# A change to a kernel

A Trainium2 kernel in raw Bass. Each change is traced through the code before it is run; then its result is given, and at the end why.

## The inputs

From the reference program:

~~~python
kernel_name = 'mk_flamingo_gated_d1_seqx_r8_75d11d'
~~~

The reference program's inputs, by name, type and shape:

~~~text
x: float32 [4, 512, 128]
ctx_1024: float32 [4, 77, 128]
mask_BxS2_bk0: bool [4, 77]
g_xattn: float32 [1]
g_ffn: float32 [1]
L0_xattn_W_Q: float32 [128, 128]
L0_xattn_b_Q: float32 [128]
L0_xattn_W_K: float32 [128, 128]
L0_xattn_b_K: float32 [128]
L0_xattn_W_V: float32 [128, 128]
L0_xattn_b_V: float32 [128]
L0_xattn_W_O: float32 [128, 128]
L0_xattn_b_O: float32 [128]
L0_ffn_Wr: float32 [128, 8]
L0_ffn_Wg: float32 [8, 128, 64]
L0_ffn_Wu: float32 [8, 128, 64]
L0_ffn_Wd: float32 [8, 64, 128]
L0_ffn_Sg: float32 [128, 128]
L0_ffn_Su: float32 [128, 128]
L0_ffn_Sd: float32 [128, 128]
L0_ffn_expert_bias: float32 [8]
~~~

## The kernel

This version passes the check below. Parts that the changes do not touch are left out, as marked.

~~~python
from contextlib import ExitStack
import concourse.bass as bass
from concourse import mybir
F32 = mybir.dt.float32
F32R = mybir.dt.float32r
U8 = mybir.dt.uint8
ALU = mybir.AluOpType
ACT = mybir.ActivationFunctionType
AX = mybir.AxisListType
P = 128
B = 4
S = 512
D = 128
NT = S // P
H = 16
DH = D // H
LK = 77
G = 4
HG = H // G
GR = HG * DH
TERMS = 3
KR = TERMS * GR
MR = 2 * H
GK = HG * LK
HALF = 2 * GK
NC = 5
CH = 2 * NC
GS = 436
E = 8
# ... lines 30 to 33 left out
EPS = 1e-5
QB = 3
PR = 4
HR = 4
# ... lines 38 to 44 stand in the diff
def kx_parts(half, c):
    parts = []
    if P * c < GK:
        parts.append((2 * half, 2 * half * GS + P * c))
    if P * c + chunk_rows(c) > GK:
        parts.append((2 * half + 1, 2 * half * GS + P + P * c))
# ... lines 51 to 83 stand in the diff
        order += [("mx", b, n) for b, n in max_due(step)]
        for stage in ("mt", "k"):
            order += [(stage, b) for b in due(stage, step)]
        order += [("vr", b, i) for b, i in repeats_due(step)]
# ... lines 88 to 93 stand in the diff
def build(nc, x, ctx, mask, mask_t, g_att, g_ffn, w_q, b_q, b_qx, w_k, b_k, w_v, b_v, w_o, b_o,
          w_r, w_g, w_u, w_d, s_g, s_u, s_d, e_bias, out):
    with ExitStack() as stack:
        def sb(name, shape, dt=F32):
            return stack.enter_context(nc.sbuf_tensor(name, shape, dt))
        def ps(name):
            return stack.enter_context(nc.psum_tensor(name, [P, 512], F32))
        def sem(name):
            return stack.enter_context(nc.semaphore(name))
# ... lines 103 to 106 left out
        WQ = sb("WQ", [D, D]); WK = sb("WK", [D, D]); WV = sb("WV", [D, D]); WO = sb("WO", [D, D])
        BQ = sb("BQ", [D, 1]); BV = sb("BV", [D, 1]); BO = sb("BO", [P, D])
        BK = sb("BK", [KR, G]); BQX = sb("BQX", [KR, G])
        GATES = sb("GATES", [P, 2]); TG = sb("TG", [P, 2])
        WR = sb("WR", [D, E]); EB = sb("EB", [P, E])
# ... lines 112 to 118 stand in the diff
        BVB = sb("BVB", [D, P])
        BIAS = sb("BIAS", [P, D])
        SEL = sb("SEL", [LK, 3, LK])
        VER = sb("VER", [P, NC, B])
        BD = sb("BD", [P, NC, H // 2, DH])
        MK = sb("MK", [KR, HG])
# ... lines 125 to 136 left out
        ST1 = sb("ST1", [P, B, NT, 6]); MV1 = sb("MV1", [P, B, NT, 2])
        VE1 = sb("VE1", [P, B, NT]); RS1 = sb("RS1", [P, B, NT])
        XN = sb("XN", [P, 2, NT, D]); XNT = sb("XNT", [D, 2, S])
        QH = sb("QH", [D, 2, S], F32R); QL = sb("QL", [D, 2, S], F32R)
        QX = sb("QX", [KR + MR, QB, G, S], F32R)
        KF = sb("KF", [KR, 2, G, LK]); KS = sb("KS", [KR, 2, G, LK], F32R)
        KX = sb("KX", [KR + MR, QB, G * GS], F32R)
# ... lines 144 to 150 stand in the diff
        ST2 = sb("ST2", [P, B, NT, 6]); MV2 = sb("MV2", [P, B, NT, 2])
        VE2 = sb("VE2", [P, B, NT]); RS2 = sb("RS2", [P, B, NT])
        XN2 = sb("XN2", [P, NT, D])
        X2H = sb("X2H", [D, B, S], F32R); X2L = sb("X2L", [D, B, S], F32R)
        WQX = PROB[:, 0, 0:TERMS * D].rearrange("p (g j r) -> p g j r", g=G, j=TERMS)
# ... lines 156 to 160 left out
        RA = sb("RA", [P, B, NT, E]); RB = sb("RB", [P, B, NT, E]); RW = sb("RW", [P, B, NT, E])
        RHL = sb("RHL", [P, B, NT, RR], F32R)
# ... lines 163 to 182 stand in the diff
        dve = sem("dve")
        prep = sem("prep")
        var1_ready = sem("var1_ready"); xn_ready = sem("xn_ready"); ql_ready = sem("ql_ready")
        ct_ready = sem("ct_ready"); cv_ready = sem("cv_ready"); ks_ready = sem("ks_ready"); ver_ready = sem("ver_ready"); den_ready = sem("den_ready")
        mhl_ready = sem("mhl_ready")
        bias_ready = sem("bias_ready")
        drained = sem("drained")
        at_ready = sem("at_ready"); x1_ready = sem("x1_ready"); var2_ready = sem("var2_ready")
        xn2_ready = sem("xn2_ready"); x2l_ready = sem("x2l_ready"); lg_ready = sem("lg_ready")
        dm_ready = sem("dm_ready"); rhl_ready = sem("rhl_ready")
# ... lines 193 to 199 stand in the diff
        filled = sem("filled")
        t1_done = sem("t1_done"); q_done = sem("q_done"); bo_done = sem("bo_done")
        s_done = sem("s_done"); pv_done = sem("pv_done");
        o_done = sem("o_done"); t2_done = sem("t2_done"); lg_done = sem("lg_done");
        gate_done = sem("gate_done"); rw_done = sem("rw_done"); y_chunk = sem("y_chunk"); y_done = sem("y_done")
        last_hidden = sem("last_hidden")
        PREP_MK, PREP_MI, PREP_TILE, PREP_SELE0, PREP_SEL, PREP_SELE, PREP_RV, PREP_AI, PREP_WO, PREP_BVB = range(1, 11)
        CT_READY = [1, 2, 3, 3]
        CONST_ID, CONST_RHL, CONST_PAD, CONST_BD, CONST_RANK = 1, 2, 3, 5, 6
        Q0_BANK = [sring[0], sring[1], acc[0], acc[1]]
# ... lines 210 to 217 left out
        def _(sp):
# ... lines 219 to 222 left out
            sp.dma_start(WV[:], w_v).then_inc(d_wv, 16)
            sp.dma_start(BQ[:], col(b_q)).then_inc(d_bq1, 16)
            sp.dma_start(X[:, 2], tok(x, 2)).then_inc(d_x[2], 16)
            sp.dma_start(X[:, 3], tok(x, 3)).then_inc(d_x[3], 16)
            sp.dma_start(GATES[:, 0:1], on_all(g_att, P)).then_inc(d_gate, 16)
            sp.dma_start(GATES[:, 1:2], on_all(g_ffn, P)).then_inc(d_gate, 16)
            def send_q(b):
                if b >= QB:
                    sp.wait_ge(s_done, CH * (b - QB + 1))
                sp.wait_ge(qh_ready, b)
                for term, src in enumerate((QH, QH, QL)):
                    if src is QL:
                        sp.wait_ge(ql_ready, b)
                    for g in range(G):
# ... lines 237 to 249 stand in the diff
            sp.dma_start(WGU[:, 1, EC * P:], s_u).then_inc(d_ffn, 16)
            sp.dma_start(WD[:, 0:EC, :], w_d.rearrange("(c e) f d -> (e f) c d", c=EC)).then_inc(d_ffn, 16)
            sp.dma_start(WD[:, EC, :], s_d).then_inc(d_ffn, 16)
            sp.dma_start(WR[:], w_r).then_inc(d_ffn, 16)
            sp.dma_start(WO[:], w_o).then_inc(d_att, 16)
            sp.dma_start(BV[:], col(b_v)).then_inc(d_att, 16)
            sp.dma_start(BO[:], on_all(b_o, P)).then_inc(d_att, 16)
            sp.dma_start(EB[:], on_all(e_bias, P)).then_inc(d_att, 16)
            send_q(1)
# ... lines 259 to 266 stand in the diff
            for half in range(2):
                tiles = slice(NT // 2 * half, NT // 2 * (half + 1))
                sp.wait_ge(out_ready, B + half)
                sp.dma_start(tok(out, B - 1)[:, tiles], OUT[:, (B - 1) % 2, tiles]).then_inc(d_out[B - 1], 16)
            for b in range(B):
                sp.wait_ge(d_out[b], 32 if b == B - 1 else 16)
        @block.gpsimd
        def _(pool):
            steps = [0]
            def step(ins):
                steps[0] += 1
                ins.then_inc(pool_step, 1)
                pool.wait_ge(pool_step, steps[0])
            step(pool.memset(ID[:], 0.0))
            pool.affine_select(out=ID[:], in_=ID[:], compare_op=ALU.not_equal, fill=1.0, base=0,
# ... lines 282 to 295 stand in the diff
                step(pool.tensor_scalar(AI[:, b, 0], ID[0:LK, 0:LK], VC[:, b:b + 1], None, ALU.mult))
                step(pool.tensor_scalar(SPREAD[:, b], INV[:, b], RV[:, b:b + 1], None, ALU.mult))
                pool.tensor_tensor(AI[:, b, 0], AI[:, b, 0], SPREAD[:, b], ALU.add).then_inc(mix_ready, 1)
# ... lines 299 to 303 left out
            pool.affine_select(out=BD[:], in_=BD[:], compare_op=ALU.is_ge, fill=0.0, base=LK - 1,
                               pattern=[[-P, NC], [LK, H // 2], [0, DH]], channel_multiplier=-1).then_inc(const_ready, 2)
            for e in range(E):
                last = pool.memset(RANK[:, e:e + 1], float(E - e))
# ... lines 308 to 315 stand in the diff
                pool.tensor_tensor(XR[:, b], X[:, b], BIAS[:].unsqueeze(1).to_broadcast([P, NT, D]), ALU.add).then_inc(xb_ready, 1)
            def denominators(b):
                if b == 0:
                    pool.wait_ge(ver_ready, 1)
                if b >= QB:
                    pool.wait_ge(pv_done, CH * (b - QB + 1))
                pool.tensor_tensor(VBD[:, b % QB].rearrange("p c a (t n) -> p c (a t) n", t=2)[:, :, 1:3], BD[:].rearrange("p c h d -> p c (h d)").unsqueeze(2).to_broadcast([P, NC, 2, D // 2]),
                                   VER[:, :, b:b + 1].unsqueeze(3).to_broadcast([P, NC, 2, D // 2]), ALU.mult).then_inc(den_ready, 1)
            def ffn_weights(part):
                pool.wait_ge(s_done, FFN_WEIGHTS[part])
# ... lines 326 to 329 left out
                elif part == 1:
                    pool.wait_ge(wffn_ready, 2)
                    pool.tensor_tensor(WRX[:, 1], WR[:], WRX[:, 0].bitcast(F32), ALU.subtract).then_inc(wffn_ready, 1)
                    pool.tensor_tensor(WGUL[:], WGU[:], WGUH[:].bitcast(F32), ALU.subtract).then_inc(wffn_ready, 1)
# ... lines 334 to 359 stand in the diff
                for b in due("pick", now):
                    pool.wait_ge(dm_ready, b + 1)
                    pool.tensor_tensor(EX[:, b], EULER[:], DM[:, b], ALU.pow).then_inc(ex_ready, 1)
        @block.scalar
        def _(act):
            nc.scalar.preload_act_table_set("natural_log_exp_and_others")
            act.dma_start(MASK8[:], mask.rearrange("(o b) k -> o b k", o=1).to_broadcast([LK, B, LK])).then_inc(d_mask, 16)
            act.dma_start(MASKT[:], mask_t).then_inc(d_mask, 16)
            act.dma_start(CTX[:], ctx.rearrange("b k d -> k b d")).then_inc(d_ctx, 16)
            act.dma_start(WQ[:], w_q).then_inc(d_wq, 16)
            act.dma_start(WK[:], w_k).then_inc(d_wk, 16)
            for term in range(TERMS):
# ... lines 372 to 377 stand in the diff
            repeated(WKX[:], WK).then_inc(wqx_ready, 1)
            def xnt(b):
                act.wait_ge(t1_done, b + 1)
                if b == 2:
# ... lines 382 to 393 stand in the diff
            def context(pair):
                act.wait_ge(ct_done, pair + 2)
                pairs = slice(2 * pair, 2 * pair + 2)
                both = post[:, 0:4 * LK].rearrange("p (b a k) -> p b a k", b=2, a=2)
                act.activation(CTV[:, pairs].rearrange("p b (r k) -> p b r k", r=3),
                               both[:, :, 1].unsqueeze(2).to_broadcast([D, 2, 3, LK]), ACT.Copy).then_inc(cv_ready, 1)
                if pair == 0:
                    act.activation(CTK[:, 1], both[:, 1, 0], ACT.Copy).then_inc(ct_ready, 1)
                else:
                    act.activation(CTK[:, pairs], both[:, :, 0], ACT.Copy).then_inc(ct_ready, 1)
                    act.activation(VER[:].rearrange("p c b -> p (c b)"), post[:, 4 * LK:4 * LK + NC * B], ACT.Copy).then_inc(ver_ready, 1)
            def first_queries(g):
                act.wait_ge(q0_done, g + 1)
                act.activation(QX[0:KR, 0, g], Q0_BANK[g][0:KR, :], ACT.Identity, bias=BQX[:, g:g + 1]).then_inc(q0h_ready, 1)
            def indicator(s):
                act.activation(KX[KR:KR + MR, s].rearrange("p (g c) -> p g c", g=G)[:, :, 0:GK]
                               .rearrange("p g (h k) -> p g h k", h=HG),
                               MI[KR:KR + MR, :].rearrange("p (g h) -> p g h", g=G).unsqueeze(3).to_broadcast([MR, G, HG, LK]),
                               ACT.Copy).then_inc(ind_ready, 1)
            def kx(b, heads=range(HG)):
                act.wait_ge(ks_ready, b + 1)
                if b >= QB:
                    act.wait_ge(s_done, CH * (b - QB + 1))
                for h in heads:
                    act.activation(KX[0:KR, b % QB].rearrange("p (g c) -> p g c", g=G)[:, :, LK * h:LK * h + LK],
                                   KS[:, b % 2].bitcast(F32), ACT.Copy, scale=MK[:, h:h + 1]).then_inc(kx_ready, 1)
            def exp(n):
                rows = chunk_rows(n % NC)
                act.wait_ge(s_done, n + 1)
                if n >= PR:
                    act.wait_ge(pv_done, n - PR + 1)
                act.activation(PROB[0:rows, n % PR], sring[n % 2][0:rows, :], ACT.Exp, scale=DH ** -0.5).then_inc(exp_ready, 1)
            def inverse(b, half):
                n = 2 * b + half
                num, den = (slice(0, 64), slice(64, P)) if half == 0 else (slice(64, P), slice(0, 64))
                act.wait_ge(pv_done, NC * (n + 1))
                act.activation(LD[num], acc[n % 2][den, :], ACT.Ln).then_inc(ln_ready, 1)
                act.wait_ge(ln_ready, n + 1)
                if n >= 2:
                    act.wait_ge(at_ready, n - 1)
                act.activation(RD[num], LD[num], ACT.Exp, scale=-1.0).then_inc(rd_ready, 1)
# ... lines 435 to 444 stand in the diff
            first_queries(3)
# ... lines 446 to 466 stand in the diff
                    act.wait_ge(drained, DRAIN[("up", n - 2)] + 1)
                act.activation(SL[:, n % 2], sring[n % 2][:], ACT.Silu).then_inc(silu_ready, 1)
            for now in range(CHUNKS + FFN):
                if now < CHUNKS:
                    exp(now)
                else:
                    silu(now - CHUNKS)
# ... lines 474 to 485 stand in the diff
                for b in due("x2h", now):
                    x2h(b)
        @block.vector
        def _(v):
            steps = [0]
            def step(ins):
                steps[0] += 1
                ins.then_inc(dve, 1)
                v.wait_ge(dve, steps[0])
# ... lines 495 to 507 left out
            def ln1_stats(b):
                v.wait_ge(d_x[b], 16)
                stats(X, ST1, MV1, b, var1_ready)
            def ln1_apply(b):
                v.wait_ge(rs1_ready, b + 1)
                if b >= 2:
                    v.wait_ge(t1_done, b - 1)
                for t in range(NT):
                    v.tensor_scalar(XN[:, b % 2, t], X[:, b, t], MV1[:, b, t, 0:1], RS1[:, b, t:t + 1],
                                    ALU.subtract, ALU.mult).then_inc(xn_ready, 1)
            def ql(b):
                v.wait_ge(q_done, b)
# ... lines 520 to 526 stand in the diff
                v.scalar_tensor_tensor(QX[lo, 0, g], Q0_BANK[g][lo, :], BQX[lo, g:g + 1], QX[lo, 0, g].bitcast(F32),
# ... lines 528 to 534 stand in the diff
                                BK[:].unsqueeze(2).to_broadcast([KR, G, LK]), ALU.add).then_inc(drained, 1)
                v.wait_ge(drained, DRAIN[("k", b)] + 1)
                if b >= 2:
                    v.wait_ge(kx_ready, HG * (b - 1))
                step(v.tensor_copy(KS[:, b % 2], KF[:, b % 2]))
                lo = slice(GR, 2 * GR)
                v.tensor_tensor(KS[lo, b % 2], KF[lo, b % 2], KS[lo, b % 2].bitcast(F32), ALU.subtract).then_inc(ks_ready, 1)
            def keys_vr(b, i):
                bank = full(("vr", b, i))
                first, last = 4 * i, min(4 * i + 4, NC)
                if i == 0 and b >= QB:
                    v.wait_ge(pv_done, CH * (b - QB + 1))
                v.tensor_tensor(VBD[:, b % QB, first:last].rearrange("p c a (t n) -> p c (a t) n", t=2)[:, :, 0:4:3],
                                bank[:, 0:(last - first) * D].rearrange("p (c a n) -> p c a n", a=2, n=D // 2),
                                BD[:, first:last].rearrange("p c h d -> p c (h d)").unsqueeze(2).to_broadcast([P, last - first, 2, D // 2]),
                                ALU.mult).then_inc(drained, 1)
            def maximum(b, n):
                bank = full(("mx", b, n))
                t, j = max_unit(b, n)
                h0, h1 = MAXJ[j]
                v.tensor_reduce(MX[:, b, t, h0:h1], bank[:, 0:(h1 - h0) * LK].rearrange("p (h k) -> p h k", k=LK), AX.X, ALU.max).then_inc(drained, 1)
            def split_max(b):
                v.wait_ge(drained, DRAIN[("mx", b, 3 * NT - 1)] + 1)
                mx = MX[:, b].rearrange("p t (g r) -> p (t g) r", g=G)
                hl = MHL[:, b].rearrange("p t g m r -> p (t g) m r")
                step(v.tensor_scalar(hl[:, :, 0, :], mx, -1.0, None, ALU.mult))
# ... lines 561 to 573 stand in the diff
            def routing_rows(b):
                v.tensor_tensor(RWT[:, b].rearrange("p (t n) -> p t n", t=NT), full(("rt", b))[:, 0:P].unsqueeze(1).to_broadcast([P, NT, P]),
                                TILE[:].unsqueeze(2).to_broadcast([P, NT, P]), ALU.mult).then_inc(drained, 1)
            def normalise(b, half):
# ... lines 578 to 582 left out
                v.tensor_tensor(AT[num], acc[n % 2][num, :], RD[num], ALU.mult).then_inc(at_ready, 1)
            def last_normalise(part):
                n = 2 * B - 1
                num, den, toks = slice(64, P), slice(0, 64), slice(S // 2 * part, S // 2 * (part + 1))
# ... lines 587 to 595 left out
            def residual(b):
# ... lines 597 to 608 left out
            def x2l(b):
# ... lines 610 to 615 left out
            def pick(b, k, logits):
# ... lines 617 to 624 left out
            def first_pick(b):
# ... lines 626 to 645 left out
            def finish_rows(b):
# ... lines 647 to 649 left out
                bank = y_bank[b % 2]
                v.tensor_tensor(OUT[:, b % 2].rearrange("p t d -> p (t d)"), bank[:], XR[:, b].rearrange("p t d -> p (t d)"), ALU.add).then_inc(out_ready, 1)
            def first_keys(h):
                v.wait_ge(ks_ready, 1)
                v.tensor_scalar(KX[0:KR, 0].rearrange("p (g c) -> p g c", g=G)[:, :, LK * h:LK * h + LK],
                                KS[:, 0].bitcast(F32), MK[:, h:h + 1], None, ALU.mult).then_inc(kx_ready, 1)
            v.wait_ge(const_ready, CONST_ID)
            v.tensor_reduce(MK[:], ID[0:KR, 0:KR].rearrange("p (j h d) -> p h j d", j=TERMS, h=HG), AX.XY, ALU.add).then_inc(prep, 1)
            v.tensor_reduce(MI[KR:KR + MR].rearrange("p (g h) -> p g h", g=G), ID[KR:KR + MR, KR:KR + MR].rearrange("p (g j h) -> p g h j", g=G, j=2), AX.X, ALU.add).then_inc(prep, 1)
            v.tensor_reduce(TILE[:], ID[:].rearrange("p (t r) -> p t r", t=NT), AX.X, ALU.add).then_inc(prep, 1)
            v.tensor_reduce(SELE0[:], ID[:].rearrange("p (t j e) -> p e t j", t=NT, j=4)[:, :, :, 0:2], AX.XY, ALU.add).then_inc(prep, 1)
            v.tensor_copy(SEL[:], ID[0:LK, 0:LK].unsqueeze(1).to_broadcast([LK, 3, LK])).then_inc(prep, 1)
            v.wait_ge(prep, PREP_SELE0)
            v.tensor_copy(SELE[:], SELE0[:].unsqueeze(2).to_broadcast([P, E, FE])).then_inc(prep, 1)
            ln1_stats(0)
            v.wait_ge(d_mask, 32)
# ... lines 666 to 700 stand in the diff
                bank = full(("up", n))
                if n < HR:
# ... lines 703 to 708 left out
                if n == FFN - 1:
                    for at in (slice(0, S // 2), slice(S // 2, S)):
                        v.tensor_tensor(HID[:, n % HR, at], SL[:, n % 2, at], bank[:, at], ALU.mult).then_inc(last_hidden, 1)
                elif c == FC - 1:
                    v.tensor_tensor(HID[:, n % HR], SL[:, n % 2], bank[:], ALU.mult).then_inc(drained, 1)
# ... lines 714 to 769 left out
            for half in range(2):
                v.wait_ge(y_done, B + half)
                tiles = slice(NT // 2 * half, NT // 2 * (half + 1))
                v.tensor_tensor(OUT[:, (B - 1) % 2, tiles], (y_bank[(B - 1) % 2], post)[half][:].rearrange("p (t d) -> p t d", t=NT)[:, tiles],
                                XR[:, B - 1, tiles], ALU.add).then_inc(out_ready, 1)
        @block.tensor
# ... lines 776 to 800 stand in the diff
                pe.matmul(post[:, 0:LK], CTX[:, 0], AI[:, 0, 0], start=True, stop=True).then_inc(ct_done, 1)
            def context(pair):
# ... lines 803 to 805 left out
                for b in (2 * pair, 2 * pair + 1):
                    at = 2 * LK * (b - 2 * pair)
                    last = pe.matmul(post[:, at:at + 2 * LK], CTX[:, b], AI[:, b].rearrange("p a k -> p (a k)"), start=True, stop=True)
                if pair == 1:
                    for c in range(NC):
                        at = P * c % LK
                        last = pe.matmul(post[:, 4 * LK + B * c:4 * LK + B * c + B], SEL[:].rearrange("p a k -> p (a k)")[:, at:at + P], VE[:],
# ... lines 813 to 816 left out
            def keys_k(b):
                bank = drained_bank(("k", b))
                pe.wait_ge(ct_ready, CT_READY[b])
                for g in range(G):
                    last = pe.matmul(bank[0:KR, LK * g:LK * g + LK], WKX[:, g].rearrange("p a r -> p (a r)"), CTK[:, b],
                                     start=True, stop=True)
                last.then_inc(filled, 1)
            def keys_vr(b, i):
                bank = drained_bank(("vr", b, i))
                pe.wait_ge(cv_ready, b // 2 + 1)
                for c in range(4 * i, min(4 * i + 4, NC)):
                    at = P * c % LK
                    last = pe.matmul(bank[:, D * (c - 4 * i):D * (c - 4 * i + 1)], CTV[:, b, at:at + P], WV[:], start=True, stop=True)
                last.then_inc(filled, 1)
            def maximum(b, n):
                bank = drained_bank(("mx", b, n))
# ... lines 833 to 835 left out
                while h < h1:
                    g, end = h // HG, min(h1, (h // HG + 1) * HG)
                    at = GS * g + LK * (h - HG * g)
# ... lines 839 to 842 left out
            def max_rows(b):
                bank = drained_bank(("mt", b))
                pe.wait_ge(mhl_ready, b + 1)
                pe.transpose(bank[:, 0:P], MHL[:, b].rearrange("p t g m r -> p (t g m r)").bitcast(F32), ID[:]).then_inc(filled, 1)
# ... lines 847 to 857 left out
            def weigh(n):
                b, i = n // CH, n % CH
# ... lines 860 to 863 left out
                if i == 0:
                    pe.wait_ge(den_ready, b + 1)
                    pe.wait_ge(drained, DRAIN[("vr", b, 0)] + 1)
                if i == NC - 1:
                    pe.wait_ge(drained, DRAIN[("vr", b, 1)] + 1)
                pe.wait_ge(exp_ready, n + 1)
                last = pe.matmul(acc[(2 * b + half) % 2][:], VBD[0:rows, b % QB, c, half], PROB[0:rows, n % PR],
                                 start=(c == 0), stop=(c == NC - 1))
# ... lines 872 to 877 stand in the diff
                last.then_inc(o_done, 1)
            def t2(b):
                pe.wait_ge(xn2_ready, NT * (b + 1))
                for t in range(NT):
                    last = pe.transpose(post[:, P * t:P * t + P], XN2[:, t], ID[:])
                last.then_inc(t2_done, 1)
            def logits(b):
# ... lines 885 to 887 left out
                for t in range(NT):
                    toks = slice(P * t, P * t + P)
                    at = 2 * E * t
# ... lines 891 to 893 left out
            def routing_rows(b):
                pe.wait_ge(rhl_ready, b + 1)
                bank = drained_bank(("rt", b))
                pe.transpose(bank[:, 0:P], RHL[:, b].rearrange("p t r -> p (t r)").bitcast(F32), ID[:]).then_inc(filled, 1)
            def split_product(bank, w, c, b, done):
                at = slice(P * c, P * c + P)
# ... lines 900 to 902 left out
            def gate_up(n):
# ... lines 904 to 910 left out
                if c < EC:
# ... lines 912 to 916 left out
                    pe.wait_ge(drained, DRAIN[("rt", b)] + 1)
                    pe.matmul(rw_bank[:], SELE[:, 2 * c:2 * c + 2].rearrange("p e f -> p (e f)"), RWT[:, b], start=True, stop=True).then_inc(rw_done, 1)
            def down(n):
                b, k = n // FC, n % FC
                b, c = ffn_chunk(n)
                bank = y_bank[b % 2]
                if n < FFN - 1:
# ... lines 924 to 929 stand in the diff
                    pe.wait_ge(lg_ready, B)
                first, final = ((0,), (NT - 1,)) if b < B - 1 else ((0, NT // 2), (NT // 2 - 1, NT - 1))
                if k == 0 and b >= 2:
                    pe.wait_ge(out_ready, b - 1)
                for t in range(NT):
                    if n == FFN - 1 and t % (NT // 2) == 0:
                        pe.wait_ge(last_hidden, t // (NT // 2) + 1)
                    if b == B - 1 and t == NT // 2:
                        bank = post
                    last = pe.matmul(bank[:, D * t:D * t + D], HID[:, n % HR, P * t:P * t + P], WDG[:, c],
# ... lines 940 to 942 left out
                last.then_inc(y_done if k == FC - 1 else y_chunk, 1)
            pe.wait_ge(const_ready, CONST_ID)
            spin(acc[1], 17)
            t1(0)
            first_context()
            spin(acc[1], 2)
            pe.wait_ge(wqx_ready, 2)
            pe.wait_ge(xnt_ready, 1)
            first_queries(0)
            keys_k(0)
            for g in range(1, G):
                first_queries(g)
            pe.wait_ge(mix_ready, 1)
            context(0)
            pe.wait_ge(kx_ready, HG)
            for n in range(3 * NT):
# ... lines 959 to 989 stand in the diff
                        pe.wait_ge(wffn_ready, 4)
                    gate_up(now - CHUNKS)
                for b, n in max_due(now):
                    if n == 0:
                        pe.wait_ge(kx_ready, HG * (b + 1))
                        pe.wait_ge(d_q[b], 16 * TERMS * G)
                    maximum(b, n)
                for b in due("t1", now):
                    t1(b)
                for b in due("q", now):
                    q(b)
                for _ in due("bo", now):
# ... lines 1002 to 1047 left out
~~~

## The check

Each version is built for the chip and then run in the instruction-level simulator with its race detector on. The run must end, and the outputs must be finite and agree with the reference within bounds. A version can fail by a data race, a semaphore race, a deadlock, NaN or inf, wrong values, a read of memory that it has not written, or a refusal by the build. The simulator fills memory that was never written with NaN and refuses most reads of bytes that still belong to an earlier tile. The race detector takes semaphore waits and drains, with what follows from them, as order. Queue order serves between TensorE's matmuls and transposes, except in the row-tile case below; on another engine it does not order a compute instruction's write after an earlier compute instruction's read, whatever the distance. It also counts as data races, when nothing orders them, two engines on one PSUM bank and 32-partition quadrant, reads included; two matmuls from different row tiles of one tiling mode into one bank and quadrant; and two Pool instructions in which different Q7 cores both read or both write the same 16 partitions, the cores being counted from each operand's start partition. A wait on an engine's compute instruction covers its earlier compute instructions. Most reads of SBUF or PSUM bytes last written under another tensor's name are refused, padding included.

## Change 1, to the kernel above

~~~diff
--- before.py
+++ after.py
@@ -38,7 +38,7 @@
 LAG = 2
 CHUNKS = CH * B
 FFN = FC * B
-MAX_RUN = {1: [2, 2, 2, 2, 2, 2], 2: [2, 2, 2, 2, 2, 1, 1], 3: [2, 2, 2, 2, 2, 1, 1]}
+MAX_RUN = [2, 2, 2, 2, 2, 1, 1]
 MAXJ = [(0, 6), (6, 12), (12, 16)]
 def chunk_rows(c):
     return min(P, HALF - P * c)
@@ -51,33 +51,31 @@
     return parts
 STEP = {
     "ln1_stats": [None, None, 0, 6], "ln1_apply": [None, None, 1, 8],
-    "t1": [None, None, 2, 12], "xnt": [None, None, 1, 12], "q": [None, None, 3, 14],
-    "qh": [None, None, 2, 12], "ql": [None, None, 4, 14],
-    "k": [None, None, 4, 14], "kx": [None, 0, 4, 14], "vr": [0, 5, 8, 16], "den": [None, 3, 9, 16],
-    "mx": [None, 2, 9, 20], "split_max": [None, 7, 16, 26], "mt": [None, 8, 17, 27],
+    "t1": [None, None, 3, 11], "xnt": [None, None, 2, 11], "q": [None, None, 4, 13],
+    "qh": [None, None, 3, 12], "ql": [None, None, 5, 13],
+    "k": [None, None, 4, 14], "kx": [None, None, 4, 14], "vr": [1, 5, 8, 16], "den": [None, None, None, 16],
+    "mx": [None, 0, 9, 20], "split_max": [None, 6, 16, 26], "mt": [None, 7, 17, 27],
     "inverse0": [9, 16, 25, 37], "normalise0": [10, 18, 27, 39], "inverse1": [12, 22, 31, None], "normalise1": [14, 24, 33, None],
     "last_normalise": [41, 42],
-    "project": [15, 24, 34, 47], "residual": [15, 25, 35, 47], "ln2": [17, 27, 36, 48], "t2": [19, 29, 39, 50],
-    "x2h": [18, 28, 38, 50], "x2l": [19, 29, 39, 50], "logits": [20, 30, 41, 51], "sum": [20, 31, 41, 50], "first_pick": [21, 32, 44, 50], "pick": [23, 33, 45, 51],
+    "project": [15, 24, 34, 47], "residual": [15, 25, 35, 47], "ln2": [17, 27, 36, 48], "t2": [18, 28, 39, 49],
+    "x2h": [17, 27, 38, 49], "x2l": [18, 28, 39, 49], "logits": [19, 29, 41, 50], "sum": [19, 30, 41, 49], "first_pick": [20, 31, 44, 49], "pick": [22, 32, 45, 50],
     "weights": [24, 34, 46, 52], "rt": [27, 35, 48, 54],
-    "wo": [3], "bo": [4], "bias": [5],
+    "ind": [None, 6, 8], "wo": [0], "bo": [1], "bias": [1],
 }
 FFN_WEIGHTS = [11, 12, 13]
 def due(stage, step):
     return [b for b, at in enumerate(STEP[stage]) if at == step]
+K1_AT = 7
 def max_unit(b, n):
     return (n % NT, n // NT) if b == 0 else (n // len(MAXJ), n % len(MAXJ))
 def max_due(step):
-    due_now = []
-    for b in range(1, B):
-        run, at = MAX_RUN[b], step - STEP["mx"][b]
-        if 0 <= at < len(run):
-            due_now += [(b, n) for n in range(sum(run[:at]), sum(run[:at + 1]))]
-    return due_now
+    return [(b, n) for b in range(B) if STEP["mx"][b] is not None and 0 <= step - STEP["mx"][b] < len(MAX_RUN)
+            for n in range(sum(MAX_RUN[:step - STEP["mx"][b]]), sum(MAX_RUN[:step - STEP["mx"][b] + 1]))]
 def repeats_due(step):
     return [(b, i) for b in range(B) for i in range(2) if STEP["vr"][b] + i == step]
 def drain_order():
-    order = [("k", 0)] + [("mx", 0, n) for n in range(3 * NT)] + [("mt", 0), ("k", 1)]
+    order = [("k", 0)] + [("mx", 0, n) for n in range(K1_AT + 1)] + [("k", 1)]
+    order += [("mx", 0, n) for n in range(K1_AT + 1, 3 * NT)] + [("mt", 0)]
     for step in range(CHUNKS + FFN):
         if step >= CHUNKS:
             order.append(("up", step - CHUNKS))
@@ -88,6 +86,14 @@
         order += [("rt", b) for b in due("rt", step)]
     return order
 DRAIN = {use: n for n, use in enumerate(drain_order())}
+USES = drain_order()
+RING = 3
+ROWS = [2, 3, 3, 3]
+ROWS_DONE = [sum(ROWS[:b + 1]) for b in range(B)]
+def ring_bank(n):
+    return n % RING if n < DRAIN[("up", 0)] else (n - DRAIN[("up", 0)]) % 2
+def ring_before(n):
+    return max([m for m in range(n) if ring_bank(m) == ring_bank(n)], default=None)
 def ffn_chunk(n):
     b, k = n // FC, n % FC
     return b, (k - 1) % FC if b < B - 1 else k
@@ -112,7 +118,7 @@
         WGU = sb("WGU", [D, 2, FC * P])
         WD = sb("WD", [P, FC, D])
         ID = sb("ID", [P, P])
-        NEG_HALF = sb("NEG_HALF", [P, NT]); EULER = sb("EULER", [P, NT])
+        NEG_HALF = sb("NEG_HALF", [P, NT]); SMALL = sb("SMALL", [P, 1]); EULER = sb("EULER", [P, NT])
         RANK = sb("RANK", [P, E])
         WKX = sb("WKX", [D, G, TERMS, GR])
         WOG = sb("WOG", [D, D])
@@ -144,7 +150,6 @@
         VBD = sb("VBD", [P, QB, NC, 2, P])
         MX = sb("MX", [P, B, NT, H])
         MHL = sb("MHL", [P, B, NT, G, 2, HG], F32R)
-        MT = sb("MT", [P, 2, P], F32R)
         PROB = sb("PROB", [P, PR, S])
         LD = sb("LD", [P, S]); RD = sb("RD", [P, S])
         AT = sb("AT", [D, S])
@@ -163,20 +168,19 @@
         RWT = sb("RWT", [P, B, S], F32R)
         AR = sb("AR", [P, 2, S])
         SL, HID, OUT = XNT, PROB, XN
-        dring = [ps("dring0"), ps("dring1")]
+        dring = [ps(f"dring{i}") for i in range(RING)]
         sring = [ps("sring0"), ps("sring1")]
         acc = [ps("acc0"), ps("acc1")]
-        pre = ps("pre")
         post = ps("post")
-        rw_bank, y_bank = acc[0], [pre, acc[1]]
+        rw_bank, y_bank = acc[0], [dring[2], acc[1]]
+        pre = [acc[1], sring[0], post, post]
         d_x = [sem(f"d_x{b}") for b in range(B)]
         d_mask = sem("d_mask"); d_ctx = sem("d_ctx"); d_att = sem("d_att"); d_ffn = sem("d_ffn")
         d_wq = sem("d_wq"); d_wk = sem("d_wk"); d_wv = sem("d_wv"); d_gate = sem("d_gate"); d_bq = sem("d_bq"); d_bq1 = sem("d_bq1")
         d_bk = sem("d_bk")
         d_q = [sem(f"d_q{b}") for b in range(B)]
-        d_m = [sem(f"d_m{b}") for b in range(B)]
         d_out = [sem(f"d_out{b}") for b in range(B)]
-        pool_step = sem("pool_step"); mix_ready = sem("mix_ready")
+        pool_step = sem("pool_step"); mix_ready = sem("mix_ready"); ls_ready = sem("ls_ready")
         const_ready = sem("const_ready")
         xb_ready = sem("xb_ready"); rs1_ready = sem("rs1_ready"); rs2_ready = sem("rs2_ready")
         ex_ready = sem("ex_ready"); wffn_ready = sem("wffn_ready")
@@ -193,7 +197,7 @@
         ar_ready = sem("ar_ready"); out_ready = sem("out_ready")
         wqx_ready = sem("wqx_ready"); q0h_ready = sem("q0h_ready"); q0l_ready = sem("q0l_ready")
         ct_done = sem("ct_done"); q0_done = sem("q0_done")
-        tanh_ready = sem("tanh_ready"); ind_ready = sem("ind_ready"); m0_ready = sem("m0_ready")
+        tanh_ready = sem("tanh_ready"); ind_ready = sem("ind_ready"); m_ready = sem("m_ready")
         xnt_ready = sem("xnt_ready"); qh_ready = sem("qh_ready"); kx_ready = sem("kx_ready")
         exp_ready = sem("exp_ready"); ln_ready = sem("ln_ready"); rd_ready = sem("rd_ready")
         x2h_ready = sem("x2h_ready"); silu_ready = sem("silu_ready")
@@ -237,13 +241,6 @@
                         rows = slice(GR * g, GR * g + GR)
                         sp.dma_start(QX[GR * term:GR * term + GR, b % QB, g, :].bitcast(F32),
                                      src[rows, b % 2, :].bitcast(F32)).then_inc(d_q[b], 16)
-            def send_max(b):
-                if b >= QB:
-                    sp.wait_ge(s_done, CH * (b - QB + 1))
-                sp.wait_ge(drained, DRAIN[("mt", b)] + 1)
-                for t in range(NT):
-                    sp.dma_start(QX[KR:KR + MR, b % QB, :, P * t:P * t + P].bitcast(F32),
-                                 MT[MR * t:MR * t + MR, b % 2].bitcast(F32).unsqueeze(1).to_broadcast([MR, G, P])).then_inc(d_m[b], 16)
             sp.dma_start(WGU[:, 0, 0:EC * P].rearrange("d (e f) -> d e f", e=E), w_g.rearrange("e d f -> d e f")).then_inc(d_ffn, 16)
             sp.dma_start(WGU[:, 1, 0:EC * P].rearrange("d (e f) -> d e f", e=E), w_u.rearrange("e d f -> d e f")).then_inc(d_ffn, 16)
             sp.dma_start(WGU[:, 0, EC * P:], s_g).then_inc(d_ffn, 16)
@@ -259,8 +256,6 @@
             for now in range(CHUNKS):
                 for b in due("q", now):
                     send_q(b)
-                for b in due("mt", now):
-                    send_max(b)
             for b in range(B - 1):
                 sp.wait_ge(out_ready, b + 1)
                 sp.dma_start(tok(out, b), OUT[:, b % 2]).then_inc(d_out[b], 16)
@@ -282,14 +277,13 @@
                                pattern=[[-1, P]], channel_multiplier=1).then_inc(const_ready, 1)
             step(pool.memset(NEG_HALF[:], -0.5))
             step(pool.memset(EULER[:], 2.718281828459045))
+            step(pool.memset(SMALL[:], EPS))
             pool.memset(RHL[:].bitcast(F32), 0.0).then_inc(const_ready, 1)
             pad = KX[:].rearrange("p s (g c) -> p (s g) c", g=G)[:, :, GK:GS]
             pool.memset(pad.bitcast(F32), 0.0).then_inc(const_ready, 1)
             def rstd(mv, ve, rs, b, ready):
                 step(pool.tensor_scalar(ve[:, b], mv[:, b, :, 1], EPS, None, ALU.add))
                 pool.tensor_tensor(rs[:, b], ve[:, b], NEG_HALF[:], ALU.pow).then_inc(ready, 1)
-            pool.wait_ge(var1_ready, 1)
-            rstd(MV1, VE1, RS1, 0, rs1_ready)
             pool.wait_ge(prep, PREP_RV)
             step(pool.tensor_tensor(AI[:, :, 1], ID[0:LK, 0:LK].unsqueeze(1).to_broadcast([LK, B, LK]), VE[:].unsqueeze(2).to_broadcast([LK, B, LK]), ALU.mult))
             def mixing(b):
@@ -308,8 +302,6 @@
                 if e < E - 1:
                     step(last)
             last.then_inc(const_ready, 1)
-            pool.wait_ge(var1_ready, 2)
-            rstd(MV1, VE1, RS1, 1, rs1_ready)
             def residual_bias(b):
                 pool.wait_ge(d_x[b], 16)
                 pool.wait_ge(bias_ready, 1)
@@ -334,26 +326,26 @@
                 else:
                     pool.wait_ge(tanh_ready, 1)
                     pool.tensor_scalar(WDG[:], WD[:], TG[:, 1:2], None, ALU.mult).then_inc(wffn_ready, 1)
-            pool.wait_ge(const_ready, CONST_BD)
+            pool.wait_ge(const_ready, CONST_RANK)
             denominators(0)
             pool.wait_ge(var1_ready, 3)
             rstd(MV1, VE1, RS1, 2, rs1_ready)
+            pool.wait_ge(xn_ready, NT * 3)
+            denominators(1)
+            residual_bias(0)
+            residual_bias(1)
+            denominators(2)
+            pool.wait_ge(var1_ready, 4)
+            rstd(MV1, VE1, RS1, 3, rs1_ready)
             for now in range(CHUNKS + FFN):
                 for part, at in enumerate(FFN_WEIGHTS):
                     if at == now:
                         ffn_weights(part)
+                for b in due("project", now):
+                    if 1 <= b < B - 1:
+                        residual_bias(b + 1)
                 for b in due("den", now):
-                    pool.wait_ge(s_done, now)
                     denominators(b)
-                for _ in due("bias", now):
-                    residual_bias(0)
-                for b in due("ln1_stats", now):
-                    if b == 3:
-                        pool.wait_ge(var1_ready, 4)
-                        rstd(MV1, VE1, RS1, 3, rs1_ready)
-                for b in due("project", now):
-                    if b + 1 < B:
-                        residual_bias(b + 1)
                 for b in due("residual", now):
                     pool.wait_ge(var2_ready, b + 1)
                     rstd(MV2, VE2, RS2, b, rs2_ready)
@@ -372,6 +364,13 @@
                 act.dma_start(BQX[GR * term:GR * term + GR, :], b_qx).then_inc(d_bq, 16)
             def repeated(wx, w):
                 return act.activation(wx, w[:].rearrange("p (g r) -> p g r", g=G).unsqueeze(2).to_broadcast([D, G, TERMS, GR]), ACT.Copy)
+            def first_rstd(b):
+                act.wait_ge(var1_ready, b + 1)
+                act.activation(VE1[:, b], MV1[:, b, :, 1], ACT.Ln, bias=SMALL[:]).then_inc(ls_ready, 1)
+                act.wait_ge(ls_ready, b + 1)
+                act.activation(RS1[:, b], VE1[:, b], ACT.Exp, scale=-0.5).then_inc(rs1_ready, 1)
+            act.wait_ge(const_ready, CONST_RHL)
+            first_rstd(0)
             act.wait_ge(d_wq, 16)
             repeated(WQX, WQ).then_inc(wqx_ready, 1)
             act.wait_ge(d_wk, 16)
@@ -382,12 +381,12 @@
                     act.wait_ge(q0_done, G)
                 if b == 3:
                     act.wait_ge(q_done, 1)
-                act.activation(XNT[:, b % 2], pre[:], ACT.Copy).then_inc(xnt_ready, 1)
+                act.activation(XNT[:, b % 2], pre[b][:], ACT.Copy).then_inc(xnt_ready, 1)
             def qh(b):
                 act.wait_ge(q_done, b)
                 if b >= 3:
                     act.wait_ge(d_q[b - 2], 16 * TERMS * G)
-                act.activation(QH[:, b % 2], pre[:], ACT.Identity, bias=BQ[:]).then_inc(qh_ready, 1)
+                act.activation(QH[:, b % 2], pre[b][:], ACT.Identity, bias=BQ[:]).then_inc(qh_ready, 1)
             def first_context():
                 act.wait_ge(ct_done, 1)
                 act.activation(CTK[:, 0], post[:, 0:LK], ACT.Copy).then_inc(ct_ready, 1)
@@ -435,10 +434,11 @@
             def x2h(b):
                 act.wait_ge(t2_done, b + 1)
                 act.activation(X2H[:, b], post[:], ACT.Copy).then_inc(x2h_ready, 1)
+            xnt(0)
             first_context()
-            xnt(0)
             act.wait_ge(d_bq, 48)
             first_queries(0)
+            first_rstd(1)
             first_queries(1)
             kx(0, range(HG // 2))
             first_queries(2)
@@ -446,21 +446,22 @@
             context(0)
             act.wait_ge(prep, PREP_MI)
             indicator(0)
+            xnt(1)
             context(1)
-            xnt(1)
             act.wait_ge(d_bq1, 16)
             qh(1)
+            kx(1)
             act.wait_ge(d_gate, 32)
             act.activation(TG[:], GATES[:], ACT.Tanh).then_inc(tanh_ready, 1)
             nc.scalar.preload_act_table_set("natural_log_exp_and_others")
-            def first_rows(t):
-                act.wait_ge(filled, DRAIN[("mt", 0)] + 1)
-                act.activation(QX[KR:KR + MR, 0, :, P * t:P * t + P],
-                               dring[DRAIN[("mt", 0)] % 2][MR * t:MR * t + MR, 0:P].unsqueeze(1).to_broadcast([MR, G, P]), ACT.Copy).then_inc(m0_ready, 1)
-            for t in range(NT // 2):
-                first_rows(t)
-            indicator(1)
-            indicator(2)
+            def max_rows(b, t):
+                if b >= QB:
+                    act.wait_ge(s_done, CH * (b - QB + 1))
+                act.wait_ge(filled, DRAIN[("mt", b)] + 1)
+                act.activation(QX[KR:KR + MR, b % QB, :, P * t:P * t + P],
+                               dring[ring_bank(DRAIN[("mt", b)])][MR * t:MR * t + MR, 0:P].unsqueeze(1).to_broadcast([MR, G, P]), ACT.Copy).then_inc(m_ready, 1)
+            for t in range(ROWS[0]):
+                max_rows(0, t)
             def silu(n):
                 act.wait_ge(gate_done, n + 1)
                 if n >= 2:
@@ -474,12 +475,17 @@
                 for half in range(2):
                     for b in due(f"inverse{half}", now):
                         inverse(b, half)
-                if now == STEP["kx"][1]:
-                    kx(1)
+                for b in due("mt", now):
+                    max_rows(b, 0)
+                    max_rows(b, 1)
+                for b in due("mt", now - 1):
+                    max_rows(b, 2)
                 for b in due("xnt", now):
                     xnt(b)
                 for b in due("qh", now):
                     qh(b)
+                for s in due("ind", now):
+                    indicator(s)
                 for b in range(2, B):
                     if 0 <= now - STEP["kx"][b] < HG:
                         kx(b, [now - STEP["kx"][b]])
@@ -520,7 +526,7 @@
                 v.wait_ge(qh_ready, b)
                 if b >= 3:
                     v.wait_ge(d_q[b - 2], 16 * TERMS * G)
-                v.scalar_tensor_tensor(QL[:, b % 2], pre[:], BQ[:], QH[:, b % 2].bitcast(F32), ALU.add, ALU.subtract).then_inc(ql_ready, 1)
+                v.scalar_tensor_tensor(QL[:, b % 2], pre[b][:], BQ[:], QH[:, b % 2].bitcast(F32), ALU.add, ALU.subtract).then_inc(ql_ready, 1)
             def first_queries(g):
                 lo = slice(2 * GR, KR)
                 v.wait_ge(q0h_ready, g + 1)
@@ -528,7 +534,7 @@
                                        ALU.add, ALU.subtract).then_inc(q0l_ready, 1)
             def full(use):
                 v.wait_ge(filled, DRAIN[use] + 1)
-                return dring[DRAIN[use] % 2]
+                return dring[ring_bank(DRAIN[use])]
             def keys_k(b):
                 bank = full(("k", b))
                 v.tensor_tensor(KF[:, b % 2], bank[0:KR, 0:GK].rearrange("p (g k) -> p g k", g=G),
@@ -561,13 +567,10 @@
                 v.scalar_tensor_tensor(hl[:, :, 1, :], mx, -1.0, hl[:, :, 0, :].bitcast(F32), ALU.mult, ALU.subtract).then_inc(mhl_ready, 1)
             def max_rows(b):
                 bank = full(("mt", b))
-                if b == 3:
-                    v.wait_ge(d_m[1], 16 * NT)
-                v.tensor_copy(MT[:, b % 2], bank[:, 0:P]).then_inc(drained, 1)
-            def first_rows():
-                bank = full(("mt", 0))
-                for t in range(NT // 2, NT):
-                    last = v.tensor_copy(QX[KR:KR + MR, 0, :, P * t:P * t + P], bank[MR * t:MR * t + MR, 0:P].unsqueeze(1).to_broadcast([MR, G, P]))
+                if b >= QB:
+                    v.wait_ge(s_done, CH * (b - QB + 1))
+                for t in range(ROWS[b], NT):
+                    last = v.tensor_copy(QX[KR:KR + MR, b % QB, :, P * t:P * t + P], bank[MR * t:MR * t + MR, 0:P].unsqueeze(1).to_broadcast([MR, G, P]))
                     if t < NT - 1:
                         mark(last)
                 last.then_inc(drained, 1)
@@ -666,35 +669,35 @@
             mark(v.tensor_scalar(VC[:], MASKT[:], -1.0, 1.0, ALU.mult, ALU.add))
             step(v.tensor_copy(INV[:], MASK8[:]))
             step(v.tensor_reduce(NV[:], INV[:], AX.X, ALU.add))
+            ln1_apply(0)
             step(v.tensor_scalar(NV1[:], NV[:], -1.0, float(LK), ALU.mult, ALU.add))
             mark(v.tensor_scalar(ALLM[:], NV1[:], 0.0, None, ALU.is_equal))
-            ln1_apply(0)
             step(v.tensor_scalar(NV1[:], NV1[:], 1.0, None, ALU.max))
             mark(v.tensor_tensor(VE[:], VC[:], ALLM[:], ALU.add))
             step(v.reciprocal(RNV[:], NV1[:]))
             mark(v.scalar_tensor_tensor(AI[:, 0, 0], ID[0:LK, 0:LK], VC[:, 0:1], ID[0:LK, 0:LK], ALU.mult, ALU.mult))
             step(v.tensor_tensor(RV[:], RNV[:], VC[:], ALU.mult))
             v.scalar_tensor_tensor(AI[:, 0, 0], INV[:, 0], RV[:, 0:1], AI[:, 0, 0], ALU.mult, ALU.add).then_inc(prep, 2)
+            ln1_stats(1)
             v.wait_ge(d_bk, 48)
             keys_k(0)
             for h in range(HG // 2, HG):
                 first_keys(h)
             first_queries(0)
+            ln1_apply(1)
             first_queries(1)
             for n in range(3 * NT):
                 maximum(0, n)
-                if n == 0:
-                    ln1_stats(1)
                 if n == 1:
                     first_queries(2)
                 if n == 3:
-                    ln1_apply(1)
                     first_queries(3)
-                if n == 9:
+                if n == 6:
                     ql(1)
+                if n == K1_AT:
+                    keys_k(1)
             split_max(0)
-            first_rows()
-            keys_k(1)
+            max_rows(0)
             v.wait_ge(const_ready, CONST_BD)
             def hidden(n):
                 b, c = ffn_chunk(n)
@@ -776,25 +779,30 @@
         def _(pe):
             def drained_bank(use):
                 n = DRAIN[use]
-                if n >= 2:
-                    pe.wait_ge(drained, n - 1)
-                return dring[n % 2]
+                before = ring_before(n)
+                if before is not None:
+                    pe.wait_ge(drained, before + 1)
+                    if USES[before][0] == "mt":
+                        pe.wait_ge(m_ready, ROWS_DONE[USES[before][1]])
+                return dring[ring_bank(n)]
             def spin(bank, times):
                 for _ in range(times):
                     pe.matmul(bank[:, 0:P], ID[:], ID[:], start=True, stop=True)
             def t1(b):
                 if b == 1:
-                    pe.wait_ge(xnt_ready, 1)
+                    pe.wait_ge(q0l_ready, 1)
+                if b == 2:
+                    pe.wait_ge(bias_ready, 1)
                 if b >= 2:
                     pe.wait_ge(qh_ready, b - 1)
                     pe.wait_ge(ql_ready, b - 1)
                 for t in range(NT):
                     pe.wait_ge(xn_ready, NT * b + t + 1)
-                    last = pe.transpose(pre[:, P * t:P * t + P], XN[:, b % 2, t], ID[:])
+                    last = pe.transpose(pre[b][:, P * t:P * t + P], XN[:, b % 2, t], ID[:])
                 last.then_inc(t1_done, 1)
             def q(b):
                 pe.wait_ge(xnt_ready, b + 1)
-                pe.matmul(pre[:], WQ[:], XNT[:, b % 2], start=True, stop=True).then_inc(q_done, 1)
+                pe.matmul(pre[b][:], WQ[:], XNT[:, b % 2], start=True, stop=True).then_inc(q_done, 1)
             def first_context():
                 pe.wait_ge(d_ctx, 16)
                 pe.wait_ge(prep, PREP_AI)
@@ -872,6 +880,9 @@
                 last.then_inc(pv_done, 1)
             def project(b):
                 pe.wait_ge(at_ready, 2 * b + 2)
+                if b == 0:
+                    pe.wait_ge(qh_ready, B - 1)
+                    pe.wait_ge(ql_ready, B - 1)
                 pe.wait_ge(*((lg_ready, b) if b >= 1 else (bias_ready, 1)))
                 for t in range(NT):
                     last = pe.matmul(post[:, D * t:D * t + D], AT[:, P * t:P * t + P], WOG[:], start=True, stop=True)
@@ -924,6 +935,7 @@
                     pe.wait_ge(drained, DRAIN[("up", n)] + 1)
                 if k == 0 and b == 0:
                     pe.wait_ge(wffn_ready, 5)
+                    pe.wait_ge(drained, DRAIN[("up", 0)])
                 if k == 0 and b == 1:
                     pe.wait_ge(at_ready, 2 * B)
                 if k == 0 and b == B - 1:
@@ -959,31 +971,34 @@
                 if n % NT == 0:
                     pe.wait_ge(q0l_ready, n // NT + 2)
                 if n in (2, 3, 4, 7, 9, 10, 11):
-                    spin(sring[0], 2)
+                    spin(sring[1], 2)
+                if n == 3:
+                    t1(1)
                 if n == 5:
+                    q(1)
+                if n == 7:
                     pe.wait_ge(mix_ready, B - 1)
                     pe.wait_ge(prep, PREP_SEL)
                     context(1)
-                if n == 6:
-                    t1(1)
-                if n == 8:
-                    q(1)
                 maximum(0, n)
-            spin(sring[0], 2)
+                if n == K1_AT:
+                    keys_k(1)
+            spin(sring[1], 2)
             max_rows(0)
-            keys_k(1)
-            spin(sring[0], 3)
+            spin(sring[1], 3)
             pe.wait_ge(d_wv, 16)
             pe.wait_ge(drained, DRAIN[("mt", 0)] + 1)
-            pe.wait_ge(m0_ready, NT // 2)
-            pe.wait_ge(kx_ready, HG)
+            pe.wait_ge(m_ready, ROWS_DONE[0])
             pe.wait_ge(const_ready, CONST_PAD)
             for now in range(CHUNKS + FFN + LAG):
                 if now < CHUNKS:
+                    if now == 0:
+                        pe.wait_ge(ql_ready, 1)
                     if now % CH == 0:
                         pe.wait_ge(ind_ready, min(now // CH + 1, QB))
                         if now > 0:
-                            pe.wait_ge(d_m[now // CH], 16 * NT)
+                            pe.wait_ge(drained, DRAIN[("mt", now // CH)] + 1)
+                            pe.wait_ge(m_ready, ROWS_DONE[now // CH])
                     scores(now)
                 elif now < CHUNKS + FFN:
                     if now == CHUNKS:
~~~

### Trace

1. Hunks in order.
- `MAX_RUN` becomes one list; `STEP` entries move; `K1_AT`, `ring_bank`, `ring_before`, `ROWS` and `ROWS_DONE` appear; key unit 1 moves into the first maxima.
- `SMALL` [P, 1] is added and `MT` is removed.
- PSUM: `dring` has three banks, `pre` becomes `[acc[1], sring[0], post, post]`, and `y_bank` becomes `[dring[2], acc[1]]`.
- Semaphores: `ls_ready` is new, `m_ready` replaces `m0_ready`, and `d_m` goes.
- SP loses `send_max`. Pool loses `rstd` for batches 0 and 1, and its denominators and biases move.
- ACT gains `first_rstd`, has `xnt(0)` before `first_context`, and gets `max_rows`; it reads `pre[b]`.
- DVE reads `pre[b]`, gets a new `max_rows`, and its startup is reordered.
- PE: `drained_bank`, `t1`, `q`, `project`, `down` and the startup spins change.

2. PSUM total. Three `dring`, two `sring`, two `acc` and one `post` make eight tensors of [P, 512] fp32, 2 KiB per partition each. The Trainium skill's PSUM page gives eight banks per partition, so they fit exactly. SBUF loses `MT` and gains a 4-byte column, so no space question arises.

3. `SMALL` and `first_rstd`. Does ACT read `SMALL` before Pool writes it? Pool runs `step(pool.memset(SMALL[:], EPS))` and then the RHL memset, which raises `const_ready` to 2. ACT runs `act.wait_ge(const_ready, CONST_RHL)` with value 2. The write precedes the read. The Ln result in `VE1` passes `ls_ready` b + 1 before Exp reads it. ACT gives `rs1_ready` values 1 and 2, and Pool gives 3 only after `var1_ready` 3. DVE produces that after its own wait for `rs1_ready` 2 in `ln1_apply(1)`. No mixed increment is found.

4. `m_ready`. ACT increments twice for batch 0 and three times for each later one, giving 2, 5, 8, 11. `ROWS_DONE` is [2, 5, 8, 11]. DVE copies t = 2, 3 for batch 0 and t = 3 for the others, so the rows of `QX` are covered. The scores wait on `drained` for the DVE part and on `m_ready` for the ACT part. The counts agree.

5. `pre[1] = sring[0]`. `Q0_BANK[0]` is also `sring[0]`. `t1(1)` waits `q0l_ready` 1. DVE raises that after reading the bank, and DVE itself waited `q0h_ready` 1, which covers the ACT read. The spins between maxima now use `sring[1]`, which is `Q0_BANK[1]`; the maximum loop begins with `q0l_ready` 0 + 2 = 2, so both readers of that bank are finished. `scores(0)` reuses `sring[0]` after `ql_ready` 1. That bank is ordered.

6. `pre[0] = acc[1]`. The writers of `acc[1]` at startup on PE, in order, are these lines, which the diff leaves alone:
`spin(acc[1], 17)`
`t1(0)`
`first_context()`
`spin(acc[1], 2)`
`pe.wait_ge(wqx_ready, 2)`
`pe.wait_ge(xnt_ready, 1)`
Under the old code `t1(0)` wrote the separate bank `pre`. Now `last = pe.transpose(pre[b][:, P * t:P * t + P], XN[:, b % 2, t], ID[:])` with b = 0 writes `acc[1]` columns 0:128, 128:256, 256:384, 384:512. The first spin lies before it on the same engine and is harmless.

7. The second spin executes `pe.matmul(bank[:, 0:P], ID[:], ID[:], start=True, stop=True)` twice, so it puts an identity into `acc[1]` columns 0:128, over the transpose of token tile 0. The reader is ACT: `act.wait_ge(t1_done, b + 1)` and then `act.activation(XNT[:, b % 2], pre[b][:], ACT.Copy).then_inc(xnt_ready, 1)`, reading all 512 columns of `acc[1]`. Does any wait hold the spin until that read ends?

8. The candidates lie between `t1(0)` and the spin, in `first_context`: `pe.wait_ge(d_ctx, 16)` and `pe.wait_ge(prep, PREP_AI)`. `d_ctx` comes from a DMA that ACT issued at its start, before the copy. `PREP_AI` is 8: six single increments and then the `AI[:, 0, 0]` write with `then_inc(prep, 2)`. Before that write DVE waits for `d_mask` 32, its own steps, and `rs1_ready` 1 in `ln1_apply(0)`. The last is raised by `first_rstd(0)`, which stands before `xnt(0)` on ACT, so it says nothing of the copy. `t1_done` is PE's own. The only wait that covers the copy is `pe.wait_ge(xnt_ready, 1)`, and it follows the spin.

9. The reverse direction also gives no order. ACT's `t1_done` wait is met by the transposes and does not cover the later spin, and `first_context` on ACT, with its `ct_done` wait, now stands after `xnt(0)`. The spin and the copy therefore touch `acc[1]`, all four quadrants, from two engines with nothing between them. The PSUM page of the Trainium skill says that a TensorE write and a ScalarE read in one bank and quadrant at once raise a collision. The same bytes in columns 0:128 are involved too.

10. Later users of `acc[1]`: `first_queries(3)` comes after the `xnt_ready` wait, so that reuse is ordered. `pre[2]` and `pre[3]` are `post`; `t1(2)` waits `bias_ready` 1 and `qh_ready` 1, and `project(0)` waits `qh_ready` 3 and `ql_ready` 3. `y_bank[0] = dring[2]` is guarded by `pe.wait_ge(drained, DRAIN[("up", 0)])`, which counts every earlier drain. Nothing there comes before step 9's fault.

11. Progress: `t1(0)` needs `xn_ready`, whose chain is `var1_ready`, `first_rstd(0)`, `ln1_apply(0)`. None waits on PE, so startup reaches the contested lines.

12. Weighing. The unordered pair in steps 7 to 9 is present on every schedule and sits at the very start of the kernel. If the spin lands first, values would be wrong as well, but the race detector judges by order and should report the pair first. The forecast is a data race on bank `acc[1]` between the second warm-up spin and ACT's copy of the batch 0 transpose.

Verdict before the run: it fails with a data race (chance of passing: 4 in 100).

### Result

The version failed with a data race.

~~~text
PsumBankConflict: PSUM bank conflict (core 0): PE WRITE(acc1) and the earlier Activation READ(acc1) both use PSUM bank 6, partitions 0-31, and nothing orders them: the earlier instruction is Activation instruction #13 and engine PE is only synchronized with Activation instructions through #10.
Prior Instruction I-268 : ACT Activation wait:S[t1_done]>=1 out=[dt.float32@XNT_set:[[1024, 128], [1, 512]]] in=[dt.float32@acc1_set:[[512, 128], [1, 512]], 0, 1, 0] func=ActivationFunctionType.Copy  update:S[xnt_ready]++1
Current Instruction I-1338 :  PE Matmult out=[dt.float32@acc1_set:[[512, 128], [1, 128]]] in=[dt.float32@ID_set:[[128, 128], [1, 128]], dt.float32@ID_set:[[128, 128], [1, 128]]] start_tensor_calc=True stop_tensor_calc=True tile_size=(128, 128) tile_position=(0, 0) 
~~~

## Trying a fix

This is the fault of steps 6 to 9: I-1338 is a matmul of the second `spin(acc[1], 2)`, writing columns 0:128, and I-268 is `xnt(0)` reading bank 6. PE is synchronized with Activation only through #10, and the read is #13. The spin needs a bank without a pending reader.

~~~diff
--- before.py
+++ after.py
@@ -958,5 +958,5 @@
             t1(0)
             first_context()
-            spin(acc[1], 2)
+            spin(sring[1], 2)
             pe.wait_ge(wqx_ready, 2)
             pe.wait_ge(xnt_ready, 1)
~~~

At this point `sring[1]` has no earlier user, and its next writer is `first_queries(1)` on PE, behind the spin in queue order. Its readers wait for that product. `acc[1]` is then rewritten only by `first_queries(3)`, after `xnt_ready` 1. The warm-up keeps its place and count, and no bank is added. The remaining risk is a second fault in the moved steps or left-out waits, which this early report would have hidden. Chance of passing: 80 in 100.

The patched version passed the check.

The run confirms that no reported conflict or second fault remains in the simulator; the patched version was not run on a chip. The patch cures the fault, with no wait added and nothing given up. The forecast's "rewritten only by `first_queries(3)`" is false: `weigh` and `y_bank[1]` write `acc[1]` too, later on PE, behind the same wait. The body of PE's `first_queries` is among the left-out lines; that it writes `Q0_BANK[g]` is inferred from its readers on ACT and DVE. Putting `pe.wait_ge(xnt_ready, 1)` before the spin would also serve, but would hold the warm-up for ACT's copy.

## Why change 1 failed

The rule is the checker's: two engines on one PSUM bank and 32-partition quadrant need an order, reads included. Before the change the separate bank `pre` protected these lines: the transposes went there, and the spin could write `acc[1]` while ACT was still copying.

A chip is exposed too. The PSUM page of the Trainium skill says that such a collision can corrupt the read. If the spin ran before the copy, an identity would replace columns 0:128 of the transposes. No chip run is shown.

The trace in hindsight. Steps 6 to 9 decided it, and they hold in what carries the verdict. Step 6 is loose where it introduces its lines as writers of `acc[1]`: of the lines quoted only `t1(0)` and the two spins write that bank, while `first_context()` writes `post` and the waits write nothing. Recounted: `PREP_AI` is 8 from six single increments plus 2; `ROWS_DONE` is 2, 5, 8, 11; the first maximum waits for `q0l_ready` 2; the PSUM tensors number eight. The patched version keeps the other changes of banks and semaphores, so under this check the doubts closed in steps 3, 4, 5, 10 and 11 are settled, for the simulator only. The trace named no second fault, and none showed.

To carry over. When a buffer that had its own PSUM bank is moved onto a shared one, list every write to that bank between the new producer and the wait on its reader, including dummy warm-up matmuls that the diff leaves untouched.
